# A change to a kernel

A Trainium2 kernel in raw Bass. Each change is traced through the code before it is run; then its result is given, and at the end why.

## The kernel

This version passes the check below. Parts that the changes do not touch are left out, as marked.

~~~python
from contextlib import ExitStack
import concourse.bass as bass
from concourse import mybir
F32 = mybir.dt.float32
F16 = mybir.dt.float16
ALU = mybir.AluOpType
ACT = mybir.ActivationFunctionType
AX_X = mybir.AxisListType.X
P = 128
D = 128
KC = 77
NH = 16
HD = D // NH
VSCALE = 1 / 8
FD = 2 * HD
HQ = 4
QW = HQ * KC
EPS = 1e-5
QC = 8
QG = P // QC
KT = KC + P - QC
QB = 2 * HD
Q_STEP = QC * QB * NH + NH
Q_PITCH = QC * Q_STEP
NE = 8
GB = 4
GT = GB * P
# ... lines 28 to 34 stand in the diff
def wait(eng, sem, value):
    if isinstance(value, int) and value <= 0:
        return
    eng.wait_ge(sem, value)
def inside(n, lo, hi):
    return lo <= n < hi if isinstance(n, int) else True
def slots(eng, first, lo, hi, last, body):
    for n in range(first, lo):
        body(n, n % 2)
    if hi > lo:
# ... lines 45 to 51 left out
def layernorm_constants(nc, name, stats, mean, rstd, B):
    with ExitStack() as ctx:
        def sb(n, w):
            return ctx.enter_context(nc.sbuf_tensor(f"{name}_{n}", [P, w], F32))
        diff, var, sd, newton = sb("diff", B), sb("var", B), sb("sd", B), sb("newton", B)
        step = ctx.enter_context(nc.semaphore(f"{name}_step"))
        root = ctx.enter_context(nc.semaphore(f"{name}_root"))
        with nc.Block(name=name) as block:
            @block.scalar
            def _(act):
                act.wait_ge(step, 6)
                nc.scalar.activation(sd[:, :], var[:, :], ACT.Sqrt).then_inc(root, 1)
            @block.vector
            def _(dve):
                done = 0
                def link(ins):
                    nonlocal done
                    done += 1
                    ins.then_inc(step, 1)
                    dve.wait_ge(step, done)
# ... lines 72 to 87 left out
def load_x(nc, B, x, x_all, stats):
    G = 4
    with ExitStack() as ctx:
        loaded = [ctx.enter_context(nc.semaphore(f"x_loaded{g}")) for g in range(G)]
        with nc.Block(name="load") as block:
            @block.sync
            def _(sp):
                for g in range(G):
                    own = slice(g * B // G, (g + 1) * B // G)
                    sp.dma_start(x_all[:, own, :], x[:, own, :]).then_inc(loaded[g], 16)
            @block.vector
            def _(dve):
                for g in range(G):
                    dve.wait_ge(loaded[g], 16)
                    for n in range(g * B // G, (g + 1) * B // G):
                        nc.vector.bn_stats(stats[:, n, :], x_all[:, n, :])
def feature_attention(nc, B, io, x_all, stats, mean, rstd, ident, gates):
    with ExitStack() as ctx:
        def sb(n, s, d=F32):
            return ctx.enter_context(nc.sbuf_tensor("a0_" + n, s, d))
        def parts(n, s):
# ... lines 109 to 116 stand in the diff
        head_mask = sb("head_mask", [P, 8])
        fc_w, fc_b = sb("fc_w", [P, 2, D]), sb("fc_b", [P, D])
        xn = [sb(f"xn{p}", [P, D]) for p in range(2)]
        xc = [sb(f"xc{p}", [P, P + KC]) for p in range(2)]
        feat = [sb(f"feat{p}", [P, 2, P + KC]) for p in range(2)]
        kfeat = [sb(f"kfeat{p}", [P, 2, 8, KC]) for p in range(2)]
        vfeat = [parts(f"vfeat{p}", [KC, NH, FD + 1]) for p in range(2)]
        mixed = [sb(f"mixed{p}", [P, NH, FD]) for p in range(2)]
        mixed_t = [sb(f"mixed_t{p}", [P, 2, P]) for p in range(2)]
        top, shift = ([sb(f"{n}{k}", [P, HQ]) for k in range(4)] for n in ("top", "shift"))
# ... lines 127 to 142 left out
        y_ready, x_biased, x_ready = sem("y_ready"), sem("x_biased"), sem("x_ready")
        SCALE = float(D) ** -0.5
# ... lines 145 to 148 left out
        with nc.Block(name="a0") as block:
            @block.sync
            def _(sp):
                for t, src in WEIGHTS:
                    sp.dma_start(t[:, :], src).then_inc(weights_in, 16)
                sp.dma_start(fc_w[:, :, :], io["fc_w"]).then_inc(weights_in, 16)
                def slot(n, p):
                    if inside(n, 0, B):
                        wait(sp, z_ready, n - 1)
                        sp.dma_start(xc[p][:, P:P + KC], io["ctx"][:, n, :]).then_inc(ctx_in[p], 16)
                slots(sp, 0, LO, HI, B, slot)
            @block.tensor
            def _(pe):
                def prep_turn(n, p):
                    if inside(n, 0, B):
# ... lines 164 to 166 left out
                        nc.tensor.transpose(prep_ps[:, 0:P], xn[p][:, :], ident[:, :]).then_inc(xn_t, 1)
                def prep_z(n, p):
                    if inside(n, 0, B):
# ... lines 170 to 173 left out
                        for c in range(2):
                            mm = nc.tensor.matmul(prep_ps[:, 256 * c:256 * c + P + KC], fm_w[:, c, :], xc[p][:, :],
                                                  start=True, stop=True)
                        mm.then_inc(z_ready, 1)
                def prep_value(n, p):
                    if inside(n, 0, B):
                        pe.wait_ge(feat_ready, min(n + 2, B) if isinstance(n, int) else n + 2)
# ... lines 181 to 183 left out
                        mm.then_inc(value_t, 1)
# ... lines 185 to 326 left out
            def _(dve):
# ... lines 328 to 347 left out
                def shift_by_max(n, u):
                    if inside(n, 0, B):
                        dve.wait_ge(top_ready, 4 * n + u + 1)
                        if u in ON_DVE:
                            wait(dve, prob_ready, 4 * n + u - 3)
                            nc.vector.tensor_tensor(
                                prob[u][:, :, :], score_ps[u % 2][:, 0:QW].rearrange("q (h k) -> q h k", h=HQ),
                                top[u][:, :].unsqueeze(2).broadcast_to([P, HQ, KC]), ALU.subtract).then_inc(shift_ready, 1)
# ... lines 356 to 359 left out
                def low_prob(n, u):
                    if inside(n, 0, B):
                        dve.wait_ge(prob_high, 4 * n + u + 1)
                        own = [t[:, :, :].rearrange("k h q -> k (h q)") for t in prob_t[u]]
                        nc.vector.tensor_tensor(own[1], trans_ps[u % 2][0:KC, :], own[0],
                                                ALU.subtract).then_inc(prob_low, 1)
                def low_value(n, p):
                    if inside(n, 0, B):
                        dve.wait_ge(value_high, n + 1)
                        v = prep_ps[0:KC, 0:NH * FD].rearrange("k (h f) -> k h f", h=NH)
                        nc.vector.scalar_tensor_tensor(out=vfeat[p][1][:, :, 0:FD], in0=v, scalar=VSCALE,
                                                       in1=vfeat[p][0][:, :, 0:FD], op0=ALU.mult,
                                                       op1=ALU.subtract).then_inc(value_low, 1)
# ... lines 373 to 385 left out
                def residual(n):
                    if inside(n, 0, B):
                        dve.wait_ge(y_ready, n + 1)
                        dve.wait_ge(x_biased, n + 1)
                        nc.vector.tensor_tensor(x_all[:, n, :], x_all[:, n, :], fin_ps[:, 0:D],
                                                ALU.add).then_inc(x_ready, 1)
                def statistics(n):
                    if inside(n, 0, B):
                        dve.wait_ge(x_ready, n + 1)
                        nc.vector.bn_stats(stats[:, n, :], x_all[:, n, :])
                def slot(n, p):
# ... lines 397 to 404 left out
                    shift_by_max(n, 1)
                    low_prob(n - 1, 3)
                    low_value(n, p)
                    row_max(n, 2)
                    statistics(n - 3)
                    shift_by_max(n, 2)
                    low_prob(n, 0)
                    row_max(n, 3)
                    normalize(n + 3, o)
# ... lines 414 to 419 stand in the diff
        high_ready = ctx.enter_context(nc.semaphore(f"{name}_high_ready"))
        stage = [ctx.enter_context(nc.sbuf_tensor(f"{name}_stage{k}", list(high.shape), F32))
                 for k, (_, high, _, _) in enumerate(parts)]
        with nc.Block(name=name) as block:
            @block.sync
            def _(sp):
                for k, (t, (src, _, _, _)) in enumerate(zip(stage, parts)):
                    sp.dma_start(t[:, :, :], src).then_inc(loaded[k], 16)
            @block.scalar
            def _(act):
                for k, (t, (_, high, _, scale)) in enumerate(zip(stage, parts)):
                    act.wait_ge(loaded[k], 16)
                    nc.scalar.activation(high, t[:, :, :], ACT.Copy, scale=scale).then_inc(high_ready, 1)
            @block.vector
            def _(dve):
                for k, (t, (_, high, low, scale)) in enumerate(zip(stage, parts)):
                    dve.wait_ge(high_ready, k + 1)
                    flat = [v.rearrange("p a b -> p (a b)") for v in (t[:, :, :], high, low)]
                    nc.vector.scalar_tensor_tensor(out=flat[2], in0=flat[0], scalar=scale, in1=flat[1],
                                                   op0=ALU.mult, op1=ALU.subtract)
def router(nc, name, B, io, x_all, mean, rstd, ident, x_high, x_low, logits, weights, actor=None):
    G = B // GB
    with ExitStack() as ctx:
        def sb(n, s):
            return ctx.enter_context(nc.sbuf_tensor(f"{name}_{n}", s, F32))
        def ps(n):
            return [ctx.enter_context(nc.psum_tensor(f"{name}_{n}{p}", [P, GT], F32)) for p in range(2)]
        def sem(n):
            return ctx.enter_context(nc.semaphore(f"{name}_{n}"))
# ... lines 449 to 451 left out
        turn_ps, logit_ps = ps("turn_ps"), ps("logit_ps")
        weights_in = sem("weights_in")
        xn_ready, turned, xt_ready = sem("xn_ready"), sem("turned"), sem("xt_ready")
        high_ready, low_ready = sem("high_ready"), sem("low_ready")
# ... lines 456 to 458 left out
        pieces = [[t[:, :, :].rearrange("p a b -> p (a b)").rearrange("p (g w) -> p g w", g=G) for t in (t32, high, low)]
# ... lines 460 to 462 left out
        if actor:
# ... lines 464 to 467 left out
            hidden = [sb(f"hidden{p}", [AH, GT]) for p in range(2)]
# ... lines 469 to 472 left out
            tanh_ready, hidden_ready = sem("tanh_ready"), sem("hidden_ready")
            actor_ready, actor_copied = sem("actor_ready"), sem("actor_copied")
        with nc.Block(name=name) as block:
            @block.sync
            def _(sp):
                for t, src in loads:
                    sp.dma_start(t[:, :], src).then_inc(weights_in, 16)
                for t, arrived, (src, _, _) in zip(stage, stage_in, weights):
                    sp.dma_start(t[:, :, :], src).then_inc(arrived, 16)
# ... lines 482 to 546 left out
            def _(pe):
# ... lines 548 to 563 left out
                def route(g, p):
                    if inside(g, 0, G):
# ... lines 566 to 570 left out
                        mm.then_inc(logits_ready, 1)
                def actor_out(g, p):
                    if actor and inside(g, 0, G):
                        pe.wait_ge(hidden_ready, g + 1)
                        wait(pe, actor_copied, g - 1)
                        for t in range(GB):
                            mm = nc.tensor.matmul(actor_ps[p][:, MAX_K * t:MAX_K * (t + 1)],
                                                  hidden[p][:, P * t:P * (t + 1)], w2[:, :], start=True, stop=True)
                        mm.then_inc(actor_ready, 1)
# ... lines 580 to 587 left out
            def _(act):
                act.wait_ge(weights_in, 16 * len(loads))
                def copy_xn(g, p):
                    if inside(g, 0, G):
                        act.wait_ge(turned, g + 1)
                        wait(act, low_ready, g - 1)
                        wait(act, logits_ready, g - 1)
                        nc.scalar.activation(xt[p][:, :], turn_ps[p][:, :], ACT.Copy).then_inc(xt_ready, 1)
                def pre_activation(g, p):
                    if actor and inside(g, 0, G):
                        act.wait_ge(pre_ps_ready, g + 1)
                        wait(act, hidden_ready, g - 1)
                        nc.scalar.activation(pre[p][:, :], hidden_ps[p][0:AH, :], ACT.Identity,
                                             bias=b1[:, 0:1]).then_inc(pre_ready, 1)
                def tanh(g, p):
                    if actor and inside(g, 0, G):
                        act.wait_ge(cube_ready, g + 1)
                        nc.scalar.activation(cube[p][:, :], cube[p][:, :], ACT.Tanh,
                                             scale=(2.0 / 3.141592653589793) ** 0.5).then_inc(tanh_ready, 1)
                def high_weights(g):
                    if inside(g, 0, G):
                        for arrived, (t32, high, _) in zip(stage_in, pieces):
                            act.wait_ge(arrived, 16)
                            last = nc.scalar.activation(high[:, g, :], t32[:, g, :], ACT.Copy, scale=WSCALE)
                        last.then_inc(weights_high, 1)
# ... lines 613 to 620 left out
            def _(pool):
                def low_part(g, p):
                    if inside(g, 0, G):
                        pool.wait_ge(high_ready, g + 1)
                        nc.gpsimd.tensor_tensor(x_low[:, g, :], xt[p][:, :], x_high[:, g, :],
                                                ALU.subtract).then_inc(low_ready, 1)
                def cubed(g, p):
                    if actor and inside(g, 0, G):
                        pool.wait_ge(factor_ready, g + 1)
                        nc.gpsimd.tensor_tensor(cube[p][:, :], cube[p][:, :], pre[p][:, :],
                                                ALU.mult).then_inc(cube_ready, 1)
                def slot(g, p):
# ... lines 633 to 639 stand in the diff
        probs, rank, cmp_ = sb("probs", [P, B, NE]), sb("rank", [P, B, NE]), sb("cmp", [P, B, NE])
# ... lines 641 to 646 stand in the diff
        def wide(t, n=NE):
            return t[:, :].unsqueeze(2).broadcast_to([P, B, n])
        with nc.Block(name=name) as block:
            @block.sync
            def _(sp):
# ... lines 652 to 661 stand in the diff
                def link(ins):
                    nonlocal done
                    done += 1
                    ins.then_inc(step, 1)
                    dve.wait_ge(step, done)
                l3 = logits[:, :, :].rearrange("q g (t e) -> q (g t) e", e=NE)
                link(nc.vector.tensor_reduce(one[:, :], l3, AX_X, ALU.max))
                link(nc.vector.tensor_tensor(probs[:, :, :], l3, wide(one), ALU.subtract))
                dve.wait_ge(consts_in, 32)
                if actor is not None:
# ... lines 672 to 684 left out
                link(nc.vector.tensor_copy(rank[:, :, :], after[:, :].unsqueeze(1).broadcast_to([P, B, NE])))
                for d in range(1, NE):
                    ge, front, back = cmp_[:, :, 0:NE - d], slice(0, NE - d), slice(d, NE)
                    link(nc.vector.tensor_tensor(ge, probs[:, :, front], probs[:, :, back], ALU.is_ge))
                    link(nc.vector.tensor_tensor(rank[:, :, front], rank[:, :, front], ge, ALU.subtract))
                    link(nc.vector.tensor_tensor(rank[:, :, back], rank[:, :, back], ge, ALU.add))
                link(nc.vector.tensor_tensor(rank[:, :, :], rank[:, :, :], wide(allowed), ALU.is_lt))
                link(nc.vector.tensor_tensor(probs[:, :, :], probs[:, :, :], rank[:, :, :], ALU.mult))
                if actor is None:
                    link(nc.vector.tensor_reduce(total[:, :], probs[:, :, :], AX_X, ALU.add))
# ... lines 695 to 702 stand in the diff
        def sb(n, s, d=F32):
            return [ctx.enter_context(nc.sbuf_tensor(f"{name}_{n}{k}", s, d)) for k in range(RING)]
        def ps(n, k):
            return [ctx.enter_context(nc.psum_tensor(f"{name}_{n}{p}", [P, GT], F32)) for p in range(k)]
        def sem(n):
            return ctx.enter_context(nc.semaphore(f"{name}_{n}"))
        act_out, hidden = sb("act_out", [rows, GT]), sb("hidden", [rows, GT])
        high, low = sb("high", [rows, GT], F16), sb("low", [rows, GT], F16)
        in_ps = [ps(f"in{k}_", banks) for k in range(len(w_in))]
        y_ps = ps("y", 2)
        in_ready, act_ready, hidden_ready = sem("in_ready"), sem("act_ready"), sem("hidden_ready")
        high_ready, low_ready, down_done = sem("high_ready"), sem("low_ready"), sem("down_done")
        x_ready = sem("x_ready")
# ... lines 716 to 718 left out
        def groups(eng, body):
            body(0)
            with eng.Fori(1, G) as g:
                body(g)
        def late(g, m, by, body):
            if m >= by:
                body(g, m - by)
            elif not isinstance(g, int) or g > 0:
                body(g - 1, m - by + M)
        with nc.Block(name=name) as block:
            @block.tensor
            def _(pe):
                def project(g, m):
                    for k, (wh, wl) in enumerate(w_in):
                        if k == 0:
                            wait(pe, hidden_ready, M * g + m + 1 - banks)
                        dst, own = in_ps[k][m % banks][0:rows, :], slice(rows * m, rows * (m + 1))
                        nc.tensor.matmul(dst, wh[:, 0, own], x_high[:, g, :], start=True, stop=False)
                        nc.tensor.matmul(dst, wl[:, 0, own], x_high[:, g, :], start=False, stop=False)
                        mm = nc.tensor.matmul(dst, wh[:, 0, own], x_low[:, g, :], start=False, stop=True)
                    mm.then_inc(in_ready, 1)
                def down(g, m):
                    e, c = m // per, m % per
                    pe.wait_ge(low_ready, M * g + m + 1)
                    if c == 0:
                        wait(pe, x_ready, NE * g + e - 1)
                    for t in range(GB):
                        own, dst = slice(P * t, P * (t + 1)), y_ps[e % 2][:, D * t:D * (t + 1)]
                        parts = [(high, 0), (high, 1), (low, 0)]
                        for k, (h, part) in enumerate(parts):
                            mm = nc.tensor.matmul(dst, h[m % RING][:, own], w_down[part][:, m, :],
                                                  start=(c == 0 and t == 0 and k == 0), stop=(c == per - 1 and k == 2),
                                                  skip_group_check=True)
                    mm.then_inc(down_done, 1)
                def group(g):
                    for m in range(M):
                        project(g, m)
                        late(g, m, lag, down)
                groups(pe, group)
                for m in range(M - lag, M):
                    down(G - 1, m)
            @block.scalar
            def _(act):
                def split(g, m):
                    act.wait_ge(hidden_ready, M * g + m + 1)
                    wait(act, down_done, M * g + m + 1 - RING)
                    nc.scalar.activation(high[m % RING][:, :], hidden[m % RING][:, :], ACT.Copy).then_inc(high_ready, 1)
                def group(g):
                    for m in range(M):
                        act.wait_ge(in_ready, M * g + m + 1)
                        wait(act, hidden_ready, M * g + m + 1 - RING)
                        func, scale = (ACT.Silu, 1.0 / WSCALE) if gated else (ACT.Relu, 1.0 / WSCALE ** 2)
                        nc.scalar.activation(act_out[m % RING][:, :], in_ps[0][m % banks][0:rows, :], func,
                                             scale=scale).then_inc(act_ready, 1)
                        late(g, m, 1, split)
                groups(act, group)
                split(G - 1, M - 1)
            @block.vector
            def _(dve):
                def accumulate(g, e):
                    dve.wait_ge(down_done, M * g + per * (e + 1))
                    for t in range(GB):
                        n = GB * g + t
                        wait(dve, x_ready, NE * g + e)
                        last = nc.vector.scalar_tensor_tensor(
                            out=x_all[:, n, :], in0=y_ps[e % 2][:, D * t:D * (t + 1)], scalar=scores[:, n, e, :],
                            in1=x_all[:, n, :], op0=ALU.mult, op1=ALU.add)
                    last.then_inc(x_ready, 1)
                    if e == NE - 1 and stats is not None:
                        dve.wait_ge(x_ready, NE * (g + 1))
                        for t in range(GB):
                            n = GB * g + t
                            nc.vector.bn_stats(stats[:, n, :], x_all[:, n, :])
                def finish(g, m):
                    if m % per == per - 1:
                        accumulate(g, m // per)
                def group(g):
                    for m in range(M):
                        k = m % RING
                        dve.wait_ge(act_ready, M * g + m + 1)
                        wait(dve, low_ready, M * g + m + 1 - RING)
                        dst, a = hidden[k][:, :], act_out[k][:, :]
                        src = in_ps[-1][m % banks][0:rows, :]
                        scalar, op = (1.0 / WSCALE, ALU.mult) if gated else (0.0, ALU.max)
                        nc.vector.scalar_tensor_tensor(out=dst, in0=src, scalar=scalar, in1=a, op0=op,
                                                       op1=ALU.mult).then_inc(hidden_ready, 1)
                        late(g, m, lag + 1, finish)
                groups(dve, group)
                for m in range(M - lag - 1, M):
                    finish(G - 1, m)
            @block.gpsimd
            def _(pool):
                def group(g):
                    for m in range(M):
                        k = m % RING
                        pool.wait_ge(high_ready, M * g + m + 1)
                        nc.gpsimd.tensor_tensor(low[k][:, :], hidden[k][:, :], high[k][:, :],
                                                ALU.subtract).then_inc(low_ready, 1)
                groups(pool, group)
            if out is not None:
                @block.sync
                def _(sp):
                    def group(g):
                        sp.wait_ge(x_ready, NE * (g + 1))
                        sp.dma_start(by_group[0][:, g, :], by_group[1][:, g, :]).then_inc(x_stored, 16)
                    by_group = [t.rearrange("q (g t) d -> q g (t d)", t=GB) for t in (out, x_all[:, :, :])]
                    groups(sp, group)
                    sp.wait_ge(x_stored, 16 * G)
def relative_attention(nc, B, io, x_all, stats, mean, rstd, ident, gates, q_dram, r_dram):
    with ExitStack() as ctx:
        def sb(n, s, d=F32):
            return ctx.enter_context(nc.sbuf_tensor("a1_" + n, s, d))
        def parts(n, s):
            return [sb(f"{n}_{k}", s, F16) for k in ("high", "low")]
        def ps(n):
            return ctx.enter_context(nc.psum_tensor("a1_" + n, [P, 512], F32))
        def sem(n):
            return ctx.enter_context(nc.semaphore("a1_" + n))
# ... lines 837 to 869 left out
        Q_COLS, K_COLS, V_COLS, ROW_COLS = slice(0, P), slice(P, P + KC), slice(256, 256 + D), slice(384, 384 + D)
# ... lines 871 to 877 left out
        cleared, q_zeroed = sem("cleared"), sem("q_zeroed")
# ... lines 879 to 882 left out
        rows_ready, rows_high, rows_low, q_head_ready = (sem(n) for n in ("rows", "rows_high", "rows_low", "q_head"))
# ... lines 884 to 890 left out
        y_ready, x_biased, x_ready = sem("y_ready"), sem("x_biased"), sem("x_ready")
        SCALE = float(HD) ** -0.5
# ... lines 893 to 898 left out
        with nc.Block(name="a1") as block:
# ... lines 900 to 1152 left out
            def _(dve):
# ... lines 1154 to 1247 left out
                def add_relative(n, p):
                    if inside(n, 0, B):
                        dve.wait_ge(rel_divided, n + 1)
                        dve.wait_ge(divided, n + 1)
                        nc.vector.tensor_tensor(mixed[p][:, :, :], mixed[p][:, :, :], rel[p][:, :, :],
                                                ALU.add).then_inc(mixed_ready, 1)
                def residual(n):
                    if inside(n, 0, B):
                        dve.wait_ge(y_ready, n + 1)
                        dve.wait_ge(x_biased, n + 1)
                        nc.vector.tensor_tensor(x_all[:, n, :], x_all[:, n, :], fin_ps[:, 0:D],
                                                ALU.add).then_inc(x_ready, 1)
                def statistics(n):
                    if inside(n, 0, B):
                        dve.wait_ge(x_ready, n + 1)
                        nc.vector.bn_stats(stats[:, n, :], x_all[:, n, :])
# ... lines 1264 to 1290 left out
def flamingo_kernel(nc, io, out):
    B = io["x"].shape[1]
    with ExitStack() as ctx:
        def sb(n, s):
            return ctx.enter_context(nc.sbuf_tensor(n, s, F32))
        x_all = sb("x_all", [P, B, D])
        stats, mean, rstd = sb("stats", [P, B, 6]), sb("mean", [P, B, 1]), sb("rstd", [P, B, 1])
        ident, gates = sb("ident", [P, P]), sb("gates", [P, 4])
        consts_in = ctx.enter_context(nc.semaphore("consts_in"))
        gates_ready = ctx.enter_context(nc.semaphore("gates_ready"))
        with nc.Block(name="consts") as block:
            @block.scalar
            def _(act):
                act.dma_start(ident[:, :], io["ident"]).then_inc(consts_in, 16)
                act.dma_start(gates[:, :], io["gates"]).then_inc(consts_in, 16)
                act.wait_ge(consts_in, 32)
                nc.scalar.activation(gates[:, :], gates[:, :], ACT.Tanh).then_inc(gates_ready, 1)
        load_x(nc, B, io["x"], x_all, stats)
        layernorm_constants(nc, "ln0", stats, mean[:, :, 0], rstd[:, :, 0], B)
        feature_attention(nc, B, io, x_all, stats, mean, rstd, ident, gates)
        layernorm_constants(nc, "ln1", stats, mean[:, :, 0], rstd[:, :, 0], B)
        x_high = ctx.enter_context(nc.sbuf_tensor("x_high", [P, B // GB, GT], F16))
        x_low = ctx.enter_context(nc.sbuf_tensor("x_low", [P, B // GB, GT], F16))
        logits, scores = sb("logits", [P, B // GB, GB * NE]), sb("scores", [P, B, NE, 1])
        with ExitStack() as layer:
            def parts(n, s):
# ... lines 1317 to 1327 stand in the diff
        relative_attention(nc, B, io, x_all, stats, mean, rstd, ident, gates, q_dram, r_dram)
        layernorm_constants(nc, "ln3", stats, mean[:, :, 0], rstd[:, :, 0], B)
        with ExitStack() as layer:
            def parts(n, s):
                return [layer.enter_context(nc.sbuf_tensor(f"{n}_{k}", s, F16)) for k in ("high", "low")]
            w1, w2 = parts("w1", [P, 1, NE * I1]), parts("w2", [R1, NE * C1, D])
            router(nc, "r1", B, io, x_all, mean, rstd, ident, x_high, x_low, logits,
                   [(io["w1"], *w1), (io["w2"], *w2)])
            expert_scores(nc, "e1", B, io, logits, None, scores, gates[:, 3:4])
            experts(nc, "f1", B, x_high, x_low, x_all, scores, [w1], w2, R1, C1, 4, 4, out=out)
def _layout(np, a):
    B = a["x"].shape[0]
# ... lines 1340 to 1344 left out
    d["gates"] = tile(np.stack([a["g_xattn"][0], a["g_ffn"][0], a["g_xattn"][1], a["g_ffn"][1]])[None, :], (P, 1))
# ... lines 1346 to 1348 left out
    d["fm_sign"] = np.stack([head, -1.0 * head], axis=2).reshape(P, 2 * NH).astype(np.float32)
    d["fm_b"] = tile(a["L0_xattn_fm_b"], NH)[:, None]
    d["row_sign"] = np.where(row % FD < HD, 1.0, -1.0).astype(np.float32)[:, None]
    d["head_mask"] = (row[:, None] // FD == np.arange(8)[None, :]).astype(np.float32)
    d["fc_w"] = a["L0_xattn_fc_w"].T.reshape(2, P, D).transpose(1, 0, 2)
    d["fc_b"] = tile(a["L0_xattn_fc_b"][None, :], (P, 1))
    d["r0_router"] = a["L0_ffn_router_w"].T
    d["actor_w1"] = a["L0_ffn_actor_w1"].T
    d["actor_b1"] = a["L0_ffn_actor_b1"][:, None]
    d["actor_w2"] = a["L0_ffn_actor_w2"].T
# ... lines 1359 to 1367 stand in the diff
    for n in "qkvo":
        d[f"w_{n}"] = a[f"L1_xattn_W{n}"]
    d["b_q"], d["b_k"] = a["L1_xattn_bq"][:, None], a["L1_xattn_bk"][:, None]
    by_d = np.arange(D).reshape(NH, HD).T.reshape(D)
    d["w_rows"] = a["L1_xattn_Wq"][:, by_d]
    d["b_rows"] = tile(a["L1_xattn_bq"][by_d][None, :], (P, 1))
    d["high_rows"] = (row % QB < HD).astype(np.float32)[:, None]
    d["b_v"] = tile(a["L1_xattn_bv"][:, None], (1, P))
    d["b_o"] = tile(a["L1_xattn_bo"][None, :], (P, 1))
    d["head_mask16"] = head.astype(np.float32)
# ... lines 1378 to 1383 left out
def kernel(**inputs):
# ... lines 1385 to 1389 left out
    io = {k: nc.dram_tensor(f"in_{k}", v.shape, mybir.dt.from_np(v.dtype), kind="ExternalInput").ap()
# ... lines 1391 to 1395 left out
~~~

## The check

Each version is built for the chip and then run in the instruction-level simulator with its race detector on. The run must end, and the outputs must be finite and agree with the reference within bounds. A version can fail by a data race, a semaphore race, a deadlock, NaN or inf, wrong values, a read of memory that it has not written, or a refusal by the build. The simulator fills memory that was never written with NaN and refuses most reads of bytes that still belong to an earlier tile.

## Change 1, to the kernel above

~~~diff
--- before.py
+++ after.py
@@ -28,7 +28,12 @@
 AH = 50
 MAX_K = 6
 TOP_K = 2
-I0, R0, C0 = 336, 112, 3
+I0 = 336
+M0 = NE * I0 // P
+FULL = NE * (I0 // P)
+HALF = P // 2
+REST = I0 % P - HALF
+TILES = NE + NE // 2 + 1
 I1, R1, C1 = 256, 128, 2
 WSCALE = 256.0
 RING = 8
@@ -109,8 +114,10 @@
             return [sb(f"{n}_{k}", s, F16) for k in ("high", "low")]
         def ps(n):
             return ctx.enter_context(nc.psum_tensor("a0_" + n, [P, 512], F32))
+        own_semaphores = []
         def sem(n):
-            return ctx.enter_context(nc.semaphore("a0_" + n))
+            own_semaphores.append(nc.alloc_semaphore("a0_" + n))
+            return own_semaphores[-1]
         w_rep, w_sign = sb("w_rep", [P, HD]), sb("w_sign", [P, 2 * 8 * 2])
         fm_w = sb("fm_w", [P, 2, P])
         b_rep, b_sign, fm_b = sb("b_rep", [P, 1]), sb("b_sign", [P, 1]), sb("fm_b", [P, 1])
@@ -414,6 +421,8 @@
                     shift_by_max(n, 3)
                     low_prob(n, 1)
                 slots(dve, -3, LO, HI, LAST, slot)
+        nc.clear_and_free_semaphores(own_semaphores)
+        nc.all_engine_barrier()
 def split_float16(nc, name, parts):
     with ExitStack() as ctx:
         loaded = [ctx.enter_context(nc.semaphore(f"{name}_loaded{k}")) for k in range(len(parts))]
@@ -633,7 +642,7 @@
                     low_part(g + 1, 1 - p)
                     cubed(g, p)
                 slots(pool, -1, LO, HI, LAST, slot)
-def expert_scores(nc, name, B, io, logits, actor, scores, gate):
+def expert_scores(nc, name, B, io, logits, actor, scores, gate, ident=None, s_dram=None):
     with ExitStack() as ctx:
         def sb(n, s):
             return ctx.enter_context(nc.sbuf_tensor(f"{name}_{n}", s, F32))
@@ -641,6 +650,11 @@
         one, total = sb("one", [P, B]), sb("total", [P, B])
         after = sb("after", [P, NE])
         first, allowed, best = sb("first", [P, MAX_K]), sb("allowed", [P, B]), sb("best", [P, B])
+        if s_dram is not None:
+            by_expert, turned = sb("by_expert", [P, NE, B]), sb("turned", [P, NE * B])
+            turn_ps = ctx.enter_context(nc.psum_tensor(f"{name}_turn_ps", [P, NE * B], F32))
+            scores_ready, turn_ready, turn_copied, stored = (ctx.enter_context(nc.semaphore(f"{name}_{n}"))
+                                                             for n in ("scores_ready", "turn", "copied", "stored"))
         consts_in = ctx.enter_context(nc.semaphore(f"{name}_consts_in"))
         step = ctx.enter_context(nc.semaphore(f"{name}_step"))
         exped = ctx.enter_context(nc.semaphore(f"{name}_exped"))
@@ -652,10 +666,26 @@
                 sp.dma_start(after[:, :], io["experts_after"]).then_inc(consts_in, 16)
                 sp.dma_start(first[:, :], io["first_k"]).then_inc(consts_in, 16)
                 sp.wait_ge(consts_in, 32)
+                if s_dram is not None:
+                    sp.wait_ge(turn_copied, 1)
+                    rows = s_dram.rearrange("e (n t) -> (e n) t", t=P).rearrange("(c r) t -> r c t", r=P)
+                    sp.dma_start(rows, turned[:, :].rearrange("r (c t) -> r c t", t=P)).then_inc(stored, 16)
+                    sp.wait_ge(stored, 16)
             @block.scalar
             def _(act):
                 act.wait_ge(step, 2)
                 nc.scalar.activation(probs[:, :, :], probs[:, :, :], ACT.Exp).then_inc(exped, 1)
+                if s_dram is not None:
+                    act.wait_ge(turn_ready, 1)
+                    nc.scalar.activation(turned[:, :], turn_ps[:, :], ACT.Copy).then_inc(turn_copied, 1)
+            if s_dram is not None:
+                @block.tensor
+                def _(pe):
+                    pe.wait_ge(scores_ready, 1)
+                    flat = by_expert[:, :, :].rearrange("q e n -> q (e n)")
+                    for c in range(NE * B // P):
+                        mm = nc.tensor.transpose(turn_ps[:, P * c:P * (c + 1)], flat[:, P * c:P * (c + 1)], ident[:, :])
+                    mm.then_inc(turn_ready, 1)
             @block.vector
             def _(dve):
                 done = 0
@@ -695,8 +725,154 @@
                     link(nc.vector.tensor_scalar(total[:, :], total[:, :], 1e-8, None, ALU.add))
                     link(nc.vector.reciprocal(one[:, :], total[:, :]))
                     link(nc.vector.tensor_tensor(probs[:, :, :], probs[:, :, :], wide(one), ALU.mult))
-                flat = [t[:, :, :].rearrange("q n e -> q (n e)") for t in (scores[:, :, :, 0], probs)]
-                link(nc.vector.tensor_scalar(flat[0], flat[1], gate, 1.0 / WSCALE, ALU.mult, ALU.mult))
+                if s_dram is not None:
+                    nc.vector.tensor_scalar(by_expert[:, :, :].rearrange("q e n -> q n e"), probs[:, :, :], gate, None,
+                                            ALU.mult).then_inc(scores_ready, 1)
+                else:
+                    flat = [t[:, :, :].rearrange("q n e -> q (n e)") for t in (scores[:, :, :, 0], probs)]
+                    link(nc.vector.tensor_scalar(flat[0], flat[1], gate, 1.0 / WSCALE, ALU.mult, ALU.mult))
+def scored_experts(nc, name, B, x_high, x_low, x_all, s_dram, w_in, w_down, stats):
+    G, M, RING, LAG, BANKS = B // GB, M0, 7, 4, 3
+    with ExitStack() as ctx:
+        def sb(n, s, d=F32, k=RING):
+            return [ctx.enter_context(nc.sbuf_tensor(f"{name}_{n}{j}", s, d)) for j in range(k)]
+        def ps(n, k):
+            return [ctx.enter_context(nc.psum_tensor(f"{name}_{n}{p}", [P, GT], F32)) for p in range(k)]
+        def sem(n):
+            return ctx.enter_context(nc.semaphore(f"{name}_{n}"))
+        act_out, hidden = sb("act_out", [P, GT]), sb("hidden", [P, GT])
+        high, low = sb("high", [P, GT], F16), sb("low", [P, GT], F16)
+        share = sb("share", [P, GB, P], k=TILES)
+        gate_ps, up_ps, y_ps = ps("gate", BANKS), ps("up", BANKS), ps("y", 2)
+        share_in = [sem(f"share_in{k}") for k in range(TILES)]
+        gate_ready, up_ready, act_ready, hidden_ready = sem("gate"), sem("up"), sem("act"), sem("hidden")
+        scaled, high_ready, low_ready, down_done = sem("scaled"), sem("high"), sem("low"), sem("down")
+        x_ready = sem("x_ready")
+        def tile_of(m):
+            return m // 2 if m < FULL else m - FULL + NE
+        def pieces(k):
+            if k < NE:
+                return [(slice(0, P), slice(k, k + 1), P)]
+            if k < TILES - 1:
+                return [(slice(HALF * h, HALF * (h + 1)), slice(2 * (k - NE) + h, 2 * (k - NE) + h + 1), HALF) for h in range(2)]
+            return [(slice(REST * e, REST * (e + 1)), slice(e, e + 1), REST) for e in range(NE)]
+        def groups(eng, body):
+            for g in range(2):
+                body(g, g)
+            with eng.Fori(1, G // 2) as i:
+                for p in range(2):
+                    body(2 * i + p, p)
+        def late(g, p, m, by, body):
+            if m >= by:
+                body(g, p, m - by)
+            elif not isinstance(g, int) or g > 0:
+                body(g - 1, 1 - p, m - by + M)
+        with nc.Block(name=name) as block:
+            @block.sync
+            def _(sp):
+                by_group = s_dram.rearrange("e (g t q) -> g e t q", t=GB, q=P)
+                def group(g, p):
+                    for k in range(TILES):
+                        last = 2 * k + 1 if k < NE else k - NE + FULL
+                        wait(sp, scaled, M * (g - 1) + last + 1)
+                        for own, e, n in pieces(k):
+                            sp.dma_start(share[k][own, :, :], by_group[g, e].broadcast_to([n, GB, P])
+                                         ).then_inc(share_in[k], 16)
+                groups(sp, group)
+            @block.tensor
+            def _(pe):
+                def project(g, m):
+                    own = slice(P * m, P * (m + 1))
+                    for k, ((wh, wl), bank, ready) in enumerate(zip(w_in, (gate_ps, up_ps), (gate_ready, up_ready))):
+                        if k == 0:
+                            wait(pe, hidden_ready, M * g + m + 1 - BANKS)
+                        dst = bank[m % BANKS][:, :]
+                        nc.tensor.matmul(dst, wh[:, 0, own], x_high[:, g, :], start=True, stop=False)
+                        nc.tensor.matmul(dst, wl[:, 0, own], x_high[:, g, :], start=False, stop=False)
+                        nc.tensor.matmul(dst, wh[:, 0, own], x_low[:, g, :], start=False, stop=True).then_inc(ready, 1)
+                def down(g, p, m):
+                    pe.wait_ge(low_ready, M * g + m + 1)
+                    if m == 0:
+                        wait(pe, x_ready, g - 1)
+                    r = m % RING
+                    for t in range(GB):
+                        own, dst = slice(P * t, P * (t + 1)), y_ps[p][:, D * t:D * (t + 1)]
+                        for k, (h, part) in enumerate(((high, 0), (high, 1), (low, 0))):
+                            mm = nc.tensor.matmul(dst, h[r][:, own], w_down[part][:, m, :],
+                                                  start=(m == 0 and t == 0 and k == 0), stop=(m == M - 1 and k == 2),
+                                                  skip_group_check=True)
+                    mm.then_inc(down_done, 1)
+                def group(g, p):
+                    for m in range(M):
+                        project(g, m)
+                        late(g, p, m, LAG, down)
+                groups(pe, group)
+                for m in range(M - LAG, M):
+                    down(G - 1, 1, m)
+            @block.scalar
+            def _(act):
+                def split(g, p, m):
+                    r = m % RING
+                    act.wait_ge(scaled, M * g + m + 1)
+                    wait(act, down_done, M * g + m + 1 - RING)
+                    nc.scalar.activation(high[r][:, :], hidden[r][:, :], ACT.Copy).then_inc(high_ready, 1)
+                def group(g, p):
+                    for m in range(M):
+                        act.wait_ge(gate_ready, M * g + m + 1)
+                        wait(act, hidden_ready, M * g + m + 1 - RING)
+                        nc.scalar.activation(act_out[m % RING][:, :], gate_ps[m % BANKS][:, :], ACT.Silu,
+                                             scale=1.0 / WSCALE).then_inc(act_ready, 1)
+                        late(g, p, m, 2, split)
+                groups(act, group)
+                for m in range(M - 2, M):
+                    split(G - 1, 1, m)
+            @block.vector
+            def _(dve):
+                by_group = x_all[:, :, :].rearrange("q (g t) d -> q g (t d)", t=GB)
+                def scale(g, p, m):
+                    r, k = m % RING, tile_of(m)
+                    dve.wait_ge(hidden_ready, M * g + m + 1)
+                    if m >= FULL or m % 2 == 0:
+                        dve.wait_ge(share_in[k], (g + 1) * 16 * len(pieces(k)))
+                    nc.vector.tensor_tensor(hidden[r][:, :], hidden[r][:, :],
+                                            share[k][:, :, :].rearrange("p t q -> p (t q)"), ALU.mult).then_inc(scaled, 1)
+                def accumulate(g, p):
+                    dve.wait_ge(down_done, M * (g + 1))
+                    nc.vector.scalar_tensor_tensor(out=by_group[:, g, :], in0=y_ps[p][:, :], scalar=1.0 / WSCALE,
+                                                   in1=by_group[:, g, :], op0=ALU.mult, op1=ALU.add).then_inc(x_ready, 1)
+                def statistics(g, p):
+                    dve.wait_ge(x_ready, g + 1)
+                    for t in range(GB):
+                        nc.vector.bn_stats(stats[:, GB * g + t, :], x_all[:, GB * g + t, :])
+                def finish(g, p, m):
+                    if m == M - 1:
+                        accumulate(g, p)
+                def group(g, p):
+                    for m in range(M):
+                        r = m % RING
+                        dve.wait_ge(up_ready, M * g + m + 1)
+                        dve.wait_ge(act_ready, M * g + m + 1)
+                        wait(dve, low_ready, M * g + m + 1 - RING)
+                        nc.vector.scalar_tensor_tensor(out=hidden[r][:, :], in0=up_ps[m % BANKS][:, :],
+                                                       scalar=1.0 / WSCALE, in1=act_out[r][:, :], op0=ALU.mult,
+                                                       op1=ALU.mult).then_inc(hidden_ready, 1)
+                        late(g, p, m, 1, scale)
+                        late(g, p, m, LAG + 1, finish)
+                        if m == LAG + 2 and (not isinstance(g, int) or g > 0):
+                            statistics(g - 1, 1 - p)
+                groups(dve, group)
+                scale(G - 1, 1, M - 1)
+                accumulate(G - 1, 1)
+                statistics(G - 1, 1)
+            @block.gpsimd
+            def _(pool):
+                def group(g, p):
+                    for m in range(M):
+                        r = m % RING
+                        pool.wait_ge(high_ready, M * g + m + 1)
+                        nc.gpsimd.tensor_tensor(low[r][:, :], hidden[r][:, :], high[r][:, :],
+                                                ALU.subtract).then_inc(low_ready, 1)
+                groups(pool, group)
 def experts(nc, name, B, x_high, x_low, x_all, scores, w_in, w_down, rows, per, lag, banks, out=None, stats=None):
     G, M = B // GB, NE * per
     with ExitStack() as ctx:
@@ -1317,11 +1493,12 @@
                 return [layer.enter_context(nc.sbuf_tensor(f"{n}_{k}", s, F16)) for k in ("high", "low")]
             actor = layer.enter_context(nc.sbuf_tensor("actor", [P, B // GB, GB * MAX_K], F32))
             w_gate, w_up = parts("w_gate", [P, 1, NE * I0]), parts("w_up", [P, 1, NE * I0])
-            w_down = parts("w_down", [R0, NE * C0, D])
+            w_down = parts("w_down", [P, M0, D])
+            s_dram = nc.dram_tensor("expert_shares", [NE, B * P], F32).ap()
             router(nc, "r0", B, io, x_all, mean, rstd, ident, x_high, x_low, logits,
                    [(io["gate_w"], *w_gate), (io["up_w"], *w_up), (io["down_w"], *w_down)], actor)
-            expert_scores(nc, "e0", B, io, logits, actor, scores, gates[:, 1:2])
-            experts(nc, "f0", B, x_high, x_low, x_all, scores, [w_gate, w_up], w_down, R0, C0, 3, 3, stats=stats)
+            expert_scores(nc, "e0", B, io, logits, actor, scores, gates[:, 1:2], ident, s_dram)
+            scored_experts(nc, "f0", B, x_high, x_low, x_all, s_dram, [w_gate, w_up], w_down, stats)
         layernorm_constants(nc, "ln2", stats, mean[:, :, 0], rstd[:, :, 0], B)
         q_dram = [nc.dram_tensor(f"queries{p}", [QG * Q_PITCH], F16).ap() for p in range(2)]
         r_dram = [nc.dram_tensor(f"relative_values{p}", [P, D], F32).ap() for p in range(2)]
@@ -1359,9 +1536,12 @@
     d["actor_b2"] = tile(a["L0_ffn_actor_b2"][None, :], (P, 1))
     d["experts_after"] = tile(np.arange(NE - 1, -1, -1, dtype=np.float32)[None, :], (P, 1))
     d["first_k"] = tile(np.arange(-MAX_K, 0, dtype=np.float32)[None, :], (P, 1))
-    d["gate_w"] = a["L0_ffn_gate_w"].reshape(NE * I0, 1, D).transpose(2, 1, 0)
-    d["up_w"] = a["L0_ffn_up_w"].reshape(NE * I0, 1, D).transpose(2, 1, 0)
-    d["down_w"] = a["L0_ffn_down_w"].transpose(0, 2, 1).reshape(NE * C0, R0, D).transpose(1, 0, 2)
+    own = np.arange(NE * I0).reshape(NE, I0)
+    two = 2 * P
+    order = np.concatenate([own[:, :two].reshape(-1), own[:, two:two + HALF].reshape(-1), own[:, two + HALF:].reshape(-1)])
+    d["gate_w"] = a["L0_ffn_gate_w"].reshape(NE * I0, 1, D)[order].transpose(2, 1, 0)
+    d["up_w"] = a["L0_ffn_up_w"].reshape(NE * I0, 1, D)[order].transpose(2, 1, 0)
+    d["down_w"] = a["L0_ffn_down_w"].transpose(0, 2, 1).reshape(NE * I0, D)[order].reshape(M0, P, D).transpose(1, 0, 2)
     d["r1_router"] = a["L1_ffn_Wg"]
     d["w1"] = a["L1_ffn_W1"].transpose(1, 0, 2).reshape(D, 1, NE * I1)
     d["w2"] = a["L1_ffn_W2"].reshape(NE * C1, R1, D).transpose(1, 0, 2)
~~~

### Trace

1. Hunks in order.
- Constants: I0 = 336; M0 = 8*336//128 = 21; FULL = 16; HALF = 64; REST = 80-64 = 16; TILES = 13. R0 and C0 go.
- a0: `sem` uses `alloc_semaphore`; a clear-and-free and a barrier follow the block.
- `expert_scores`: by_expert, turned, turn_ps, four semaphores, PE transposes, ACT copy, SP store to s_dram, new final DVE op.
- `scored_experts`: new layer-0 expert block with rings of 7, 13 share tiles and 8 PSUM banks.
- Caller: w_down becomes [P, 21, D]; s_dram is added.
- Layout: hidden units permuted by `order`.

2. Does the permutation match the tiles? `own[:, :256]` flattened gives 256 rows per expert, so m = 2e and 2e+1 for m 0..15. Columns 256..319 give 64 per expert, 512 rows, m = 16..19, two experts each. Columns 320..335 give 16 per expert, 128 rows, m = 20. `tile_of` gives 0..7 and then 8..12. `pieces(8)` names experts 0 and 1, `pieces(11)` names 6 and 7, and `pieces(12)` puts expert e at rows 16e. The same `order` indexes gate, up and down, so the contraction is intact. 16+4+1 = 21 tiles.

3. Router with the new w_down: `pieces` cuts the flattened row into G parts. 21*128 = 2688, equal to the gate row NE*I0 = 2688, which was already cut by G. The stage for down shrinks from 3072 to 2688 words per partition and uses 128 partitions.

4. a0 semaphores: could the clear meet a pending wait? The clear is traced after `with nc.Block(name="a0")` has closed. Data already crosses blocks with no semaphore (x_low from r1 to f1, stats to ln1), so a block's end has to join the engines. `nc.all_engine_barrier()` then holds every engine back until the clear is behind it. The helper is local and only a0 uses these handles. The internals of `clear_and_free_semaphores` are not printed, so a small doubt stays.

5. Scores path. probs was completed by a linked op, then `tensor_scalar(by_expert "q e n -> q n e", probs, gate, None, mult)` increments scores_ready. PE waits for 1 and transposes 128-column chunks. B is not printed; for B = 64, flat is 512 wide, four chunks, turn_ps exactly 2 KiB, one bank. A B that is no multiple of 16 would not split into chunks of 128 rows, but nothing printed gives such a B. Operands are fp32 in and fp32 out, with ident fp32. The transposes do not accumulate. The last one carries turn_ready; the Trainium skill's TensorE page says matmuls complete in program order, so that one increment covers all. ACT waits, copies PSUM to SBUF, and increments turn_copied; SP waits for it, stores, and waits stored 16.

6. Index of the store: turned[r, 128c+t] is the value for row 128c+r of (e n), token t. `rows` is "(e n) t" split "(c r) t -> r c t". Strides e = B*P and n = P merge. Element s_dram[e, n*128+t] results. Reading `"e (g t q) -> g e t q"` gives sample 4g+t, token q, and x_high's columns of group g are t*128+q. They agree. The s_dram write has landed before e0 ends, so the f0 reads see it.

7. Scale factors: hidden = silu(gate/W)*up/W, times share, down adds W, and accumulate multiplies by 1/W. Formerly scores carried 1/W. Equal. Does scaling before the fp16 split lose precision? high plus low keeps an absolute error near 2^-25 even for subnormals, which summed over 2688 units stays far below ordinary bounds.

8. Space: share 13*2 KiB = 26 KiB; rings 14+14+7+7 = 42 KiB; weights about 31.5 KiB. With B = 64, x_all is 32 KiB and x_high and x_low 32 KiB. About 165 KiB plus small tiles, below 208. PSUM: 3+3+2 = 8 banks, turn_ps having been released with e0.

9. PE banks. 21%3 = 0 and 21%7 = 0, so slots continue across groups. project(g, m) waits hidden_ready 21g+m-2, that is, tile m-3 of the same bank. hidden for that tile waited both act_ready and up_ready, so both banks have been read. First trip: m = 0..2 skip. m = 3 waits 1. Group 1, m = 0: waits 19, tile 18, bank 0. Correct.

10. y bank: down(g, p, 0) waits x_ready g-1, meaning group g-2 is accumulated; g = 2 waits 1. start is set only at m = 0, t = 0, k = 0. That clears the bank's bits, later t columns overwrite on first write, then add. The PSUM page's rule of first_mm on only the first matmul in the bank, with disjoint columns, is met; all outputs cover 128 partitions.

11. Ring reuse. hidden[r] at tile j waits low_ready j-6, so Pool has read j-7; that needed high_ready and scaled of j-7. act_out[r] waits hidden_ready for j-7. high[r] waits down_done for j-7, and down waited low_ready there, so Pool's read of high is past. low[r] follows high_ready(j), behind down_done(j-7). No WAR is open.

12. Same-engine dependencies on DVE: `scale` waits hidden_ready for its tile before the in-place multiply. ACT's split waits scaled. `statistics` waits x_ready g+1. Both inputs of the multiply start at partition 0. Each instruction has at most one PSUM input.

13. Share tiles. SP refills k for g after scaled 21(g-1)+last+1; k = 0 last = 1, k = 7 last = 15, k = 8 last = 16, k = 12 last = 20. g = 0 gives at most 0, skipped. g = 1, k = 0 waits 2, the second use of the tile. DVE waits share_in[k] at (g+1)*16*pieces: 16, 32 or 128 per group. Could early completions of the next group fill the count? The next group's DMAs go only after the last scaled, itself behind the full count. Odd m below 16 skips the wait, but the even m on the same queue made it. Pieces write disjoint rows. The stride-zero dimension is on the source, which may repeat.

14. Deadlock? PE turn m: project needs hidden(m-3), down(m-4) needs low(m-4), which needs split(m-4) in ACT turn m-2, which needs gate(m-2), already issued. ACT turn m: act(m), then split(m-2) needs scaled(m-2), in DVE turn m-1, and down_done(m-9), in PE turn m-5. DVE turn m: low(m-7), fine. Group end: accumulate(g-1) sits in turn 4 and needs down of tile 20, in PE turn 3 of g. PE turn 4 then waits x_ready g-1, met earlier. statistics at m = 6 follows turn 4. SP's refill of k = 0 needs early tiles only, so it runs ahead.

15. Loop ends. groups: g = 0, 1, then i from 1 to G/2-1, g = 2i+p; `late` passes g-1 with 1-p, right for both parities. G = 16 ends at g = 15, p = 1. Tails: PE down 17..20, ACT split 19, 20, DVE scale 20, accumulate and statistics with p = 1. Pool has all 21 per group. Every per-tile count closes at 21G.

16. Weighing: no fault was found. The riskiest new access is the refill of share[k] while DVE may still multiply by it, closed by `wait(sp, scaled, M * (g - 1) + last + 1)`. Residual doubt lies in the unprinted semaphore clear and in B. The forecast is that the version passes.

Verdict before the run: it passes the check (chance of passing: 84 in 100).

### Result

The version passed the check.

## Why change 1 passed

A near version failed with a semaphore race:

~~~text
SemaphoreRace: DVE (I-2501) increments semaphore 108:ln1_step from 0 to 1 but is not ordered after Pool (I-2494), which cleared it: on hardware the increment may land before that and be discarded.
~~~

From that version to this one:

~~~diff
--- before.py
+++ after.py
@@ -423,4 +423,5 @@
                 slots(dve, -3, LO, HI, LAST, slot)
         nc.clear_and_free_semaphores(own_semaphores)
+        nc.all_engine_barrier()
 def split_float16(nc, name, parts):
     with ExitStack() as ctx:
~~~

The easiest place to break is the handover of semaphores after a0. In the changed code `sem` takes each one by `alloc_semaphore`, and `nc.clear_and_free_semaphores(own_semaphores)` clears and frees them once the block has closed. Later code may receive a freed number. The next semaphores are created in `layernorm_constants(nc, "ln1", ...)`, whose DVE chain starts with `ins.then_inc(step, 1)`.

The near version lacks only `nc.all_engine_barrier()` after the clear. Its message names the pair: Pool (I-2494) cleared semaphore 108, and DVE (I-2501) incremented it as `ln1_step` from 0 to 1 with nothing ordering the two. The increment could land before the clear and be discarded. `dve.wait_ge(step, done)` might then never be met, a likely outcome but not run. That 108 was one of a0's freed semaphores is likely; the message shows only the clear and the new name.

The rule comes from the message: an increment that follows the clear of the same semaphore must be ordered after it. The end of the a0 block orders a0's own waits before the clear, but nothing orders the clear before other engines' later work. The barrier does, since DVE cannot reach ln1's increments until Pool has passed the clear. The skill pages state that engines run in parallel and synchronise only through semaphores. The pass itself settles nothing about the chip.

The trace in hindsight. The forecast was right. Step 4 decided it: it says the barrier "holds every engine back until the clear is behind it", which is the protection. It asked only whether the clear could meet one of a0's pending waits, and did not follow a freed number into `ln1_step`, so the hazard that the near version shows was reached only in part. The last step ranked the refill of `share[k]` as riskiest; no run tests that ranking.

Step 4 rested on the inside of `clear_and_free_semaphores`, and steps 5 and 8 on an unprinted B. The pass settles, for the simulator, that the clear is ordered and that the real B fits.

To carry over. When a kernel clears and frees semaphores between blocks, check both sides of the clear: that the old uses (increments and waits) are over before it, and that a barrier or a wait orders it before any engine can increment a semaphore that reuses the number.
